# A change to a kernel

A Trainium2 kernel in raw Bass. Each change is traced through the code before it is run; then its result is given, and at the end why.

## The inputs

From the reference program:

~~~python
kernel_name = 'mk_flamingo_gated_d1_seqx_r4_503bc7'
~~~

The reference program's inputs, by name, type and shape:

~~~text
x: float32 [16, 256, 256]
ctx_1024: float32 [16, 120, 256]
g_xattn: float32 [1]
g_ffn: float32 [1]
L0_xattn_fm_w: float32 [16, 16]
L0_xattn_fm_b: float32 [16]
L0_xattn_fc_w: float32 [256, 512]
L0_xattn_fc_b: float32 [256]
L0_ffn_gate_query: float32 [16, 256]
L0_ffn_log_temp: float32 []
L0_ffn_w1: float32 [16, 256, 1024]
L0_ffn_b1: float32 [16, 1024]
L0_ffn_w2: float32 [16, 1024, 256]
L0_ffn_b2: float32 [16, 256]
~~~

## The kernel

This version passes the check below. Parts that the changes do not touch are left out, as marked.

~~~python
from contextlib import ExitStack
import numpy as np
import concourse.bass as bass
from concourse import mybir
F32 = mybir.dt.float32
F32R = mybir.dt.float32r
I32 = mybir.dt.int32
U32 = mybir.dt.uint32
ALU = mybir.AluOpType
ACT = mybir.ActivationFunctionType
AX = mybir.AxisListType.X
P = 128
B, N, D = 16, 256, 256
KC = 120
HEADS, HD = 16, 16
EXP = 2 * HD
HG = P // EXP
G = HEADS // HG
T = N // P
KD = D // P
E, FF = 16, 1024
M = FF // P
CAP = int(512 * 2.0 / E)
# ... lines 24 to 27 left out
class Arena:
    def __init__(self, nc, start, end):
        self.nc, self.at, self.end = nc, start, end
    def take(self, name, shape, dt=F32):
        size = 4 * int(np.prod(shape[1:]))
        size += -size % 32
        assert self.at + size <= self.end, (name, self.at + size, self.end)
        tensor = self.nc.alloc_sbuf_tensor_at(name, shape, dt, offset=self.at)
        self.at += size
        return tensor
# ... lines 38 to 44 left out
RAW = 4
# ... lines 46 to 61 left out
        at, count = ROUND_AT[n], IN_ROUND[n]
# ... lines 63 to 94 left out
    at, left = ROUND_AT[-1], M * RAW - ROUND_AT[-1]
# ... lines 96 to 106 left out
    at = M * e + m
# ... lines 108 to 118 left out
    at = 4 * (i - SINKHORN_AT) + c - 1
    return (at // 2, at % 2) if 0 <= at < 2 * SINKHORN else (None, None)
def uses(order, kinds):
    table = {}
    for i in ITERATIONS:
        for step, part, offset, c in order:
            n, phase = sinkhorn(i, c)
            if step in ("to_n", "to_e"):
                if phase == ("to_e", "to_n").index(step) and (n > 0 or phase == 1):
                    table[step, 0, n] = len(table)
            elif 0 <= i + offset < B:
                table[step, part, i + offset] = len(table)
    for step, part, b in window_steps():
        if step in kinds and (step not in ("fc", "logits") or in_a(b, part) == (order is A_ORDER)):
            table[step, part, b] = len(table)
    return table
# ... lines 135 to 139 left out
def attention_and_routing(nc, dram, keep, dying, live, arena):
    with ExitStack() as ctx:
        sb = arena.take
        def sb2(name, shape, dt=F32):
            return [arena.take(f"{name}{h}", shape, dt) for h in range(2)]
        def ps(name):
            return ctx.enter_context(nc.psum_tensor(name, [P, 512], F32))
        def sem(name):
            return ctx.enter_context(nc.semaphore(name))
        ident, logits = keep["ident"], keep["logits"]
# ... lines 150 to 174 left out
        router_w = sb("router_w", [P, KD, E])
        neg_half = sb("neg_half", [P, T])
        eps = sb("eps", [P, T])
        x_in = [dying.take(f"x_in{r}", [P, T, D]) for r in range(NX)]
        ctx_in = [dying.take(f"ctx_in{r}", [KC, D]) for r in range(NX)]
        xn = dying.take("xn", [P, T, D])
        xcT = dying.take("xcT", [P, KD, N + KC])
        xc_hi = dying.take("xc_hi", [P, KD, N + KC], F32R)
        xc_lo = dying.take("xc_lo", [P, KD, N + KC], F32R)
        feat = [dying.take(f"feat{r}", [P, G, N + KC]) for r in range(NF)]
        probT = [dying.take(f"probT{h}", [KC, HG, 2 * N]) for h in range(2)]
        v = [dying.take(f"v{p}", [KC, G * P]) for p in range(2)]
        max_rows = [dying.take(f"max_rows{p}", [P, N], F32R) for p in range(2)]
        x_bias = [live.take(f"x_bias{r}", [P, T, D]) for r in range(NB)]
        attn_raw = [live.take(f"attn_raw{p}", [P, G, N]) for p in range(2)]
        attnT = [live.take(f"attnT{p}", [P, G, N]) for p in range(2)]
        x1_out = [live.take(f"x1_out{p}", [P, T, D]) for p in range(2)]
# ... lines 192 to 204 left out
        x2T = sb("x2T", [P, KD * P])
# ... lines 206 to 226 left out
        tanh_f, slot_row, consts, b1 = (keep[n] for n in ("tanh_f", "slot_row", "consts", "b1"))
        w_in, w_hi, w_lo, stash = (keep[n] for n in ("w_in", "w_hi", "w_lo", "stash"))
        x_rows, x_hi, x_lo = (keep[n] for n in ("x_rows", "x_hi", "x_lo"))
# ... lines 230 to 262 left out
        xT_ps = score_ps[0]
# ... lines 264 to 282 left out
        e_max, e_shift, e_exp, e_sum, e_log, e_done = (per_half("e_" + n) for n in ("max", "shift", "exp", "sum", "log", "done"))
# ... lines 284 to 290 left out
        rows_in = [sem(f"rows_in{p}") for p in range(2)]
# ... lines 292 to 301 left out
        def wide(small):
# ... lines 303 to 318 left out
        def _(sp):
# ... lines 320 to 348 left out
            def load_w1(u):
# ... lines 350 to 352 left out
                sp.dma_start(w1_part(m).rearrange("p (k f) -> p k f", k=KD),
                             dram["w1"][u // M * D:u // M * D + D, m * P:m * P + P].rearrange("(k p) f -> p k f", p=P)
                             ).then_inc(w1_in[m], 16)
            def load_w0(m):
# ... lines 357 to 361 left out
                sp.dma_start(w0_rows[r][:, 0:D].rearrange("p (k f) -> p k f", k=KD),
# ... lines 363 to 415 left out
        def _(pool):
            pool.memset(ident[:, :], 0.0).then_inc(zeroed, 1)
            pool.wait_ge(zeroed, 1)
            pool.affine_select(out=ident[:, :], in_=ident[:, :], compare_op=ALU.not_equal, fill=1.0, base=0,
# ... lines 420 to 449 left out
            def split_max(b, t):
# ... lines 451 to 456 left out
                pool.tensor_tensor(max_parts[t][:, :, G:2 * G], neg_max[t][:, :, :], max_parts[t][:, :, 0:G],
                                   ALU.subtract).then_inc(max_split, 1)
# ... lines 459 to 469 left out
            def split_w1_lo(u):
                p, m = u // M % 2, u % M
                pool.wait_ge(w1_hi_done, u + 1)
                pool.tensor_tensor(w1_lo[p][:, m, :], w1_part(m), w1_hi[p][:, m, :].bitcast(F32), ALU.subtract
                                   ).then_inc(w1_done, 1)
            def split_w0_lo(m):
                pool.wait_ge(w0_hi_done, m + 1)
                pool.tensor_tensor(w_lo[0][:, m, :], w0_rows[m % 2][:, :], w_hi[0][:, m, :].bitcast(F32), ALU.subtract
                                   ).then_inc(w0_done, 1)
            def split_hidden(m):
                pool.wait_ge(h_hi_done, m + 1)
                pool.tensor_tensor(h_lo[m % 4], hidden[m % 2], h_hi[m % 4].bitcast(F32), ALU.subtract).then_inc(h_done_pool, 1)
            def fetch_late(n):
                e, h = VISITS[n]
                pool.wait_ge(rows_turned, KD * RAW)
# ... lines 485 to 487 left out
                for t in range(T * 2):
                    pool.indirect_dma_start(
                        out=x_rows[n][t][:, :], out_offset=None, in_=keep["x2_rows"],
                        in_offset=bass.IndirectOffsetOnAxis(ap=slot_row[:, e, 4 * h + t:4 * h + t + 1], axis=0)
                    ).then_inc(keep["rows_in"][n], 16)
            def fetch_rows(e):
# ... lines 494 to 497 left out
                if e >= 2:
                    pool.wait_ge(rows_turned, KD * (e - 1))
                for t in range(T * 2):
                    pool.indirect_dma_start(
                        out=x_rows[e % 2][t][:, :], out_offset=None, in_=keep["x2_rows"][0:HALF * N, :],
                        in_offset=bass.IndirectOffsetOnAxis(ap=slot_row[:, e, t:t + 1], axis=0)
                    ).then_inc(rows_in[e % 2], 16)
# ... lines 505 to 550 left out
        def _(act):
# ... lines 552 to 558 left out
            act.activation(block_hi[:, :, :], block_w[:, :, :], ACT.Copy).then_inc(block_hi_done, 1)
# ... lines 560 to 566 left out
            def take_max(b, t, before):
                act.wait_ge(a_filled, A_USE["maxT", t, b] + 1 + before)
                act.activation(max_rows[b % 2][:, t * P:t * P + P], bank_a[:, 0:P], ACT.Copy).then_inc(a_emptied, 1)
            def take_ctx(b):
                act.wait_ge(a_filled, A_USE["cT", 0, b] + 1)
                act.activation(xcT[:, :, N:], bank_a[:, P:P + KD * KC].rearrange("p (k c) -> p k c", k=KD), ACT.Copy
                               ).then_inc(a_emptied, 1)
            def take_x(b):
                act.wait_ge(v_filled, V_USE["xnT", 0, b] + 1)
                act.activation(xcT[:, :, 0:N], value_ps[:, :].rearrange("p (k n) -> p k n", k=KD), ACT.Copy
                               ).then_inc(v_emptied, 1)
            def round_inputs(b):
                act.wait_ge(a_emptied, A_USE["cT", 0, b] + 1)
                act.wait_ge(v_emptied, V_USE["xnT", 0, b] + 1)
                act.activation(xc_hi[:, :, :], xcT[:, :, :], ACT.Copy).then_inc(xc_hi_done, 1)
# ... lines 582 to 586 left out
            def take_keys(b):
                act.wait_ge(b_filled, B_USE["v", 0, b] + 1)
                act.activation(v[b % 2][:, :], bank_b[0:KC, :], ACT.Copy).then_inc(b_emptied, 1)
            def take_values(b, h):
# ... lines 591 to 593 left out
                act.activation(attn_raw[b % 2][:, 2 * h:2 * h + 2, :], value_ps[:, :].rearrange("p (g n) -> p g n", n=N),
                               ACT.Copy).then_inc(v_emptied, 1)
            def take_x2(b, t):
                act.wait_ge(v_filled, V_USE["x2T", t, b] + 1)
                act.activation(x2T[:, :], value_ps[:, 0:KD * P], ACT.Copy).then_inc(v_emptied, 1)
# ... lines 599 to 619 left out
            def split_w1_hi(u):
# ... lines 621 to 624 left out
                act.activation(w1_hi[p][:, m, :], w1_part(m), ACT.Copy).then_inc(w1_hi_done, 1)
            def split_w0_hi(m):
# ... lines 627 to 631 left out
                act.activation(w_hi[0][:, m, :], w0_rows[m % 2][:, :], ACT.Copy).then_inc(w0_hi_done, 1)
            def activate(m):
# ... lines 634 to 641 left out
                act.activation(hidden[m % 2], stash[0][:, m, :], ACT.Gelu_apprx_tanh, bias=consts[:, 0, m:m + 1]
                               ).then_inc(gelu_done, 1)
                act.wait_ge(gelu_done, m + 1)
                act.activation(h_hi[m % 4], hidden[m % 2], ACT.Copy).then_inc(h_hi_done, 1)
            def round_rows(e, k):
                act.wait_ge(rows_turned, KD * e + k + 1)
                act.activation(x_hi[e % 2][:, k, :], xT_ps[:, :], ACT.Copy).then_inc(rows_hi_done, 1)
            def keep_raw(e, m):
# ... lines 650 to 653 left out
                act.activation(stash[e][:, m, :], hidden_ps[m % 2][:, :], ACT.Copy).then_inc(raw_kept[m % 2], 1)
# ... lines 655 to 742 left out
        def _(pe):
            def key_max(b, c, g):
                t, f = c // 2, feat[b % NF]
                for i, j in enumerate(PAIRS[c % 2]):
                    rows = slice(EXP * j, EXP * j + EXP)
# ... lines 748 to 751 left out
            def score(b, q, half):
                g, f = 2 * (q // 2) + half, feat[b % NF]
                for i, j in enumerate(PAIRS[q % 2]):
                    rows = slice(EXP * j, EXP * j + EXP)
                    pe.matmul(score_ps[i][0:KC, half * N:half * N + N], f[rows, g, N:], f[rows, g, 0:N],
                              start=True, stop=False)
            def less_max(b, q, half):
                g = 2 * (q // 2) + half
                for i, j in enumerate(PAIRS[q % 2]):
                    rows = slice(EXP * j, EXP * j + EXP)
# ... lines 762 to 765 left out
            def turn_to_n(h, n):
                pe.wait_ge(e_done[h], n + 1)
                if h == 1:
                    dst = to_n_b
                elif ("to_n", 0, n) in A_USE:
                    dst = to_n_a[0]
                    pe.wait_ge(a_emptied, A_USE["to_n", 0, n])
                else:
                    dst = to_n_a[1]
                    pe.wait_ge(v_emptied, V_USE["to_n", 0, n])
                flat = over_e_out[h][:, :, :].rearrange("p q e -> p (q e)")
                for t in range(T):
                    ins = pe.transpose(dst[:, t * P:t * P + P], flat[:, t * P:t * P + P], ident[:, :])
# ... lines 779 to 784 left out
            def turn_to_e(h, n):
# ... lines 786 to 788 left out
                for t in range(T):
                    ins = pe.transpose(to_e_ps[h][:, t * P:t * P + P], over_n[h][:, t * P:t * P + P], ident[:, :])
# ... lines 791 to 794 left out
            def turn_slots(h):
                pe.wait_ge(listed[h], 2)
                for k, twice in enumerate((at_twice, top_twice)):
                    ins = pe.transpose(slot_ps[h][:, k * P:k * P + P], twice[h][:, :, :].rearrange("p a c -> p (a c)"),
                                       ident[:, :])
                ins.then_inc(slots_turned[h], 1)
            def turn_rows(e, k):
                if e == 0 and k == 0:
                    pe.wait_ge(exp_done, 2 * 4 * B)
                if k == 0:
                    if e == RAW:
                        pe.wait_ge(keep["rows_in"][0], 64)
                    else:
                        pe.wait_ge(rows_in[e % 2], 64 * (e // 2 + 1))
                pe.wait_ge(rows_done, KD * e + k)
                for t in range(2 * T):
                    ins = pe.transpose(xT_ps[:, t * P:t * P + P], x_rows[e % 2][t][:, k * P:k * P + P], ident[:, :])
                ins.then_inc(rows_turned, 1)
            def raw_step(e, m):
                u = M * e + m
                pe.wait_ge(w1_done, u + 1)
                if m == 0:
                    pe.wait_ge(rows_done, KD * e + KD)
# ... lines 818 to 821 left out
                for n, (d, w, x) in enumerate((d, w, x) for d in range(KD)
                                              for w, x in ((w1_hi, x_hi), (w1_hi, x_lo), (w1_lo, x_hi))):
                    ins = pe.matmul(hidden_ps[m % 2][:, :], w[e % 2][:, m, d * P:d * P + P], x[e % 2][:, d, :],
                                    start=(n == 0), stop=(n == 3 * KD - 1))
# ... lines 826 to 853 left out
            def turn_max(b, t):
                pe.wait_ge(a_emptied, A_USE["maxT", t, b])
                pe.wait_ge(max_split, T * b + t + 1)
                pe.transpose(bank_a[:, 0:P], max_parts[t][:, :, :].rearrange("p j e -> p (j e)"), ident[:, :]
                             ).then_inc(a_filled, 1)
            def turn_ctx(b, after):
                pe.wait_ge(a_emptied, A_USE["cT", 0, b] - after)
                pe.wait_ge(x_loaded[b % NX], 32 * (b // NX + 1))
                for k in range(KD):
                    ins = pe.transpose(bank_a[:, P + k * KC:P + k * KC + KC], ctx_in[b % NX][:, k * P:k * P + P],
                                       ident[0:KC, 0:KC])
                ins.then_inc(a_filled, 1)
            def turn_x(b):
                pe.wait_ge(v_emptied, V_USE["xnT", 0, b])
                pe.wait_ge(xn_done, b + 1)
                for k in range(KD):
                    for t in range(T):
                        ins = pe.transpose(value_ps[:, k * N + t * P:k * N + t * P + P], xn[:, t, k * P:k * P + P],
                                           ident[:, :])
# ... lines 873 to 883 left out
            def turn_keys(b):
# ... lines 885 to 887 left out
                for g in range(G):
                    ins = pe.transpose(bank_b[0:KC, g * P:g * P + P], feat[b % NF][:, g, N:], ident[:, :])
                ins.then_inc(b_filled, 1)
            def values(b, h):
# ... lines 892 to 894 left out
                for half in range(2):
                    g = 2 * h + half
                    for j in range(HG):
                        rows = slice(EXP * j, EXP * j + EXP)
# ... lines 899 to 901 left out
            def sums(b, h):
# ... lines 903 to 906 left out
                for half in range(2):
                    g = 2 * h + half
                    for t in range(T):
                        for j in range(HG):
                            rows = slice(EXP * j, EXP * j + EXP)
# ... lines 912 to 915 left out
            def logits_of(bank):
                for k in range(KD):
                    ins = pe.matmul(bank[:, D:D + E], x2T[:, k * P:k * P + P], router_w[:, k, :],
                                    start=(k == 0), stop=(k == KD - 1))
                return ins
            def project(b, t):
                bank, filled, emptied, use = rows_bank("fc", b, t)
# ... lines 923 to 925 left out
                if there(b - 1) and with_fc(b - 1):
                    pe.wait_ge(v_emptied, V_USE["x2T", t, b - 1] + 1)
                    logits_of(bank)
                pe.wait_ge(normed, 2 * b + 2)
                pe.wait_ge(weights_in, 2 * 16)
                for g in range(G):
                    ins = pe.matmul(bank[:, 0:D], attnT[b % 2][:, g, t * P:t * P + P], fc_w[:, g, :],
                                    start=(g == 0), stop=(g == G - 1))
                ins.then_inc(filled, 1)
            def turn_x2(b, t):
                pe.wait_ge(v_emptied, V_USE["x2T", t, b])
                pe.wait_ge(x2_done, T * b + t + 1)
                for k in range(KD):
                    ins = pe.transpose(value_ps[:, k * P:k * P + P], x2[t][:, k * P:k * P + P], ident[:, :])
                ins.then_inc(v_filled, 1)
            def route(b, t):
                bank, filled, emptied, use = rows_bank("logits", b, t)
                pe.wait_ge(emptied, use)
                pe.wait_ge(v_emptied, V_USE["x2T", t, b] + 1)
                logits_of(bank).then_inc(filled, 1)
# ... lines 946 to 957 left out
            def warm_up(n):
                for _ in range(n):
                    pe.matmul(sum_ps[:, 0:P], ident[:, :], ident[:, :], start=True, stop=True)
# ... lines 961 to 1018 left out
            for step, part, b in window_steps():
# ... lines 1020 to 1028 left out
                elif step == "turn":
                    turn_rows(part, b)
# ... lines 1031 to 1036 left out
                elif step == "warm":
                    for _ in range(part):
                        pe.matmul(score_ps[1][:, 0:P], ident[:, :], ident[:, :], start=True, stop=True)
# ... lines 1040 to 1050 left out
        def _(dve):
# ... lines 1052 to 1062 left out
            def norm_x(b):
# ... lines 1064 to 1066 left out
                for t in range(T):
                    ins = dve.tensor_scalar(xn[:, t, :], x_in[b % NX][:, t, :], mean_var1[:, t, 0:1], rstd1[:, t:t + 1],
                                            ALU.subtract, ALU.mult)
                ins.then_inc(xn_done, 1)
            def split_inputs(b):
                dve.wait_ge(xc_hi_done, b + 1)
                dve.tensor_tensor(xc_lo[:, :, :], xcT[:, :, :], xc_hi[:, :, :].bitcast(F32), ALU.subtract
# ... lines 1074 to 1087 left out
            def scale_logits(bank, b, t):
                return dve.tensor_scalar(logits[:, t, b, :], bank[:, D:D + E], inv_temp[:, 0:1], None, ALU.mult)
            def add_attention(b, t):
                n, p = T * b + t + 1, b % 2
                bank, filled, emptied, use = rows_bank("fc", b, t)
# ... lines 1093 to 1096 left out
                if there(b - 1) and with_fc(b - 1):
                    scale_logits(bank, b - 1, t)
                dve.scalar_tensor_tensor(x1_out[p][:, t, :], bank[:, 0:D], tanh_x[:, 0:1], x_bias[b % NB][:, t, :],
# ... lines 1100 to 1105 left out
            def norm_x2(b, t):
# ... lines 1107 to 1110 left out
                dve.tensor_scalar(x2[t][:, :], x1_out[b % 2][:, t, :], mean_var2[t][:, 0:1], rstd2[t][:, 0:1],
                                  ALU.subtract, ALU.mult).then_inc(x2_done, 1)
            def take_logits(b, t):
                bank, filled, emptied, use = rows_bank("logits", b, t)
                dve.wait_ge(filled, use + 1)
                scale_logits(bank, b, t).then_inc(emptied, 1)
# ... lines 1117 to 1140 left out
            blocks = [P, 2 * HG, 2, HD]
            dve.tensor_tensor(block_w[:, :, :].rearrange("p w (h s e) -> p (w h) s e", h=HG, s=2),
                              map_rows[:, :].rearrange("p (j s e) -> p j s e", j=1, s=1).to_broadcast(blocks),
                              block_mask[:, :].rearrange("p (j s e) -> p j s e", s=1, e=1).to_broadcast(blocks),
# ... lines 1145 to 1147 left out
            dve.tensor_tensor(block_lo[:, :, :], block_w[:, :, :], block_hi[:, :, :].bitcast(F32), ALU.subtract
# ... lines 1149 to 1155 left out
            def route_shift(h, n):
                if n == 0:
# ... lines 1158 to 1165 left out
                    for t in range(T):
                        ins = dve.tensor_tensor(
                            over_e[h][:, HALF * t:HALF * t + HALF, :], logits[:, t, HALF * h:HALF * h + HALF, :],
                            wide(over_e_max[h][:, :])[:, HALF * t:HALF * t + HALF, :], ALU.subtract)
                    ins.then_inc(e_shift[h], 1)
                else:
# ... lines 1172 to 1177 left out
                    ins = dve.tensor_tensor(over_e[h][:, :, :], groups(to_e_ps[h]), wide(over_e_max[h][:, :]), ALU.subtract)
# ... lines 1179 to 1185 left out
            def route_out(h, n):
                dve.wait_ge(e_log[h], n + 1)
                dve.tensor_tensor(over_e_out[h][:, :, :], over_e[h][:, :, :], wide(over_e_log[h][:, :]), ALU.subtract
# ... lines 1189 to 1192 left out
            def take_to_n(n):
                if ("to_n", 0, n) in A_USE:
                    dve.wait_ge(a_filled, A_USE["to_n", 0, n] + 1)
                    src, left = to_n_a[0], a_emptied
                else:
                    dve.wait_ge(v_filled, V_USE["to_n", 0, n] + 1)
                    src, left = to_n_a[1], v_emptied
                dve.tensor_reduce(neg_top[0][:, :], src, AX, ALU.max, negate=True)
                dve.tensor_copy(over_n_in[:, :], src).then_inc(left, 1)
            def route_norm(h, n):
                dve.wait_ge(n_log[h], n + 1)
                dve.tensor_scalar(over_n[h][:, :], to_n_b if h == 1 else over_n_in[:, :], neg_top[h][:, 0:1],
                                  over_n_log[h][:, 0:1], ALU.add, ALU.subtract).then_inc(n_done[h], 1)
            def top_round(h, r):
                eight = slice(8 * r, 8 * r + 8)
# ... lines 1208 to 1222 left out
            def keep_slots(h):
                dve.wait_ge(slots_turned[h], 1)
                for u in range(2):
                    half = slice(CAP * u, CAP * u + CAP)
                    for k in range(2):
                        src = slot_ps[h][half, k * P:k * P + P].rearrange("p (t q e) -> p q e t", q=2, e=E)[:, u, :, :]
                        if k == 0:
                            dve.tensor_copy(slot_row[half, :, 4 * h:4 * h + 4], src)
                        else:
                            ins = dve.tensor_scalar(consts[half, :, M + 4 * h:M + 4 * h + 4], src,
                                                    tanh_f[half, 0:1], None, ALU.mult)
                ins.then_inc(slots_kept[h], 1)
            def split_rows(e, k):
                dve.wait_ge(rows_hi_done, KD * e + k + 1)
                dve.tensor_tensor(x_lo[e % 2][:, k, :], xT_ps[:, :], x_hi[e % 2][:, k, :].bitcast(F32), ALU.subtract
                                  ).then_inc(rows_done, 1)
            def split_hidden(m):
                dve.wait_ge(h_hi_done, m + 1)
                dve.tensor_tensor(h_lo[m % 4], hidden[m % 2], h_hi[m % 4].bitcast(F32), ALU.subtract).then_inc(h_done_dve, 1)
# ... lines 1242 to 1247 left out
            def number_rows():
# ... lines 1249 to 1256 left out
                dve.tensor_copy(consts[:, :, 0:M], b1[:, :].rearrange("p (e m) -> p e m", m=M))
# ... lines 1258 to 1286 left out
                        add_attention(i - 2, 0)
                    if phase == 1:
                        route_norm(0, n)
                    for r in top_rounds(i, c):
                        top_round(0, r)
                    if i == 1 and c == 0:
                        number_rows()
                    if i == B - 1 and c == 2:
                        list_slots(0)
            keep_slots(0)
            for step, part, b in window_steps():
                if step == "fc":
                    add_attention(b, part)
                elif step == "x2":
                    norm_x2(b, part)
                elif step == "logits":
                    take_logits(b, part)
                elif step == "sums":
                    invert_sums(b)
                elif step == "normed":
                    dve.wait_ge(recip_in[b % 2], 16 * HG * (b // 2 + 1))
                    dve.wait_ge(v_emptied, V_USE["values", 1, b] + 1)
                    dve.wait_ge(b_filled, B_USE["fc", 1, b - 2] + 1)
                    dve.tensor_tensor(attnT[b % 2][:, 2:4, :], attn_raw[b % 2][:, 2:4, :], recip_rows[b % 2][:, 2:4, :],
                                      ALU.mult).then_inc(normed, 1)
                elif step == "turn":
                    split_rows(part, b)
                elif step == "keep" and not kept_by_act(part, b):
                    keep_raw(part, b)
                elif step == "affinity":
                    for r in range(CAP // 8):
                        top_round(1, r)
                    list_slots(1)
                elif step == "slots":
                    keep_slots(1)
                elif step == "activate" and b >= 4:
                    split_hidden(b)
                elif step == "shift":
                    route_shift(1, part)
                elif step == "sum":
                    route_sum(1, part)
                    route_out(1, part)
                elif step == "to_n":
                    route_neg_top(part)
                elif step == "norm":
                    route_norm(1, part)
TS = E * CAP // 2 // P
HS = TS * P
HELD = 4
LAST_TILES = (0, 2, 1, 3)
def expert_steps():
    def a(e, ms):
        return [(e, 0, m) for m in ms]
    def b(e, ms):
        return [(e, 1, m) for m in ms]
    def in_turn(first, second):
        return [step for pair in zip(first, second) for step in pair]
    early, late, every = range(M // 2), range(M // 2, M), range(M)
    order = b(0, early)
    for e in range(1, RAW):
        order += in_turn(b(e - 1, late), a(e, early)) + in_turn(b(e, early), a(e, late))
    order += b(RAW - 1, late)
    for e in range(RAW, E):
        order += a(e, every) + b(e, every)
    return order
ORDER = expert_steps()
AT = {step: q for q, step in enumerate(ORDER)}
AT.update({(0, 0, m): m - M for m in range(M)})
FULL = [q for q, (e, h, _) in enumerate(ORDER) if h == 1 or e >= RAW]
FULL_NO = {q: f for f, q in enumerate(FULL)}
VISITS = [(e, h) for e in range(E) for h in range(2) if h == 1 or e >= RAW]
VISIT_NO = {visit: n for n, visit in enumerate(VISITS)}
LAST = {AT[e, h, M - 1]: (e, h) for e in range(E) for h in range(2)}
BIASED = {q + (2 if e < RAW else 3): (e, h) for q, (e, h) in LAST.items()}
def split_positions():
    table, at = {}, -1
    for e in range(1, E):
        free = AT[e - 2, 1, M - 1] if e >= 2 else -M
        for m in range(M):
            at = max(at + (1 if e == 1 and m < M // 2 else 2), free + 3)
# ... lines 1367 to 1377 stand in the diff
    w_in, w_loaded = keep["w_in"][m % W_RING], keep["w_loaded"][m % W_RING]
    sp.dma_start(w_in[:, 0:D].rearrange("p (k f) -> p k f", k=KD),
# ... lines 1380 to 1396 stand in the diff
    with ExitStack() as ctx:
        def sb2(name, shape, dt=F32):
            return [arena.take(f"{name}{h}", shape, dt) for h in range(2)]
        def sem(name):
# ... lines 1401 to 1417 stand in the diff
        w_hi_done, w_done = sem("w_hi_done"), sem("w_done")
        x_turned, x_hi_done, x_done = sem("x_turned"), sem("x_hi_done"), sem("x_done")
        hidden_done, gelu_done = sem("hidden_done"), sem("gelu_done")
        h_hi_done, h_done = sem("h_hi_done"), sem("h_done")
        out_added, biased, scaled = sem("out_added"), sem("biased"), sem("scaled")
        last_tiled, last_biased = sem("last_tiled"), sem("last_biased")
        scattered = [[sem(f"scattered{h}{t}") for t in range(TS)] for h in range(2)]
        block = ctx.enter_context(nc.Block())
        @block.sync
        def _(sp):
            def load_b2(e):
                if e >= 2:
                    sp.wait_ge(biased, 4 * e - 4)
                sp.dma_start(b2[e % 2][:, :], dram["b2"][e:e + 1, :].to_broadcast([P, D])).then_inc(b2_in[e % 2], 16)
            load_b2(0)
            for e in range(1, E):
                for m in range(M):
                    if e > 1 or m >= W_RING:
                        sp.wait_ge(w_done, w_no(e, m) + 1 - W_RING)
                        load_weights(sp, dram, keep, e, m)
                    if m == M // 2:
                        load_b2(e)
            for h in range(2):
                for t in range(TS):
                    sp.wait_ge(scattered[h][t], 16 * E)
        @block.gpsimd
        def _(pool):
            def split_w_lo(e, m):
                pool.wait_ge(w_hi_done, w_no(e, m) + 1)
                pool.tensor_tensor(w_lo[e % 2][:, m, :], w_in[m % W_RING][:, :], w_hi[e % 2][:, m, :].bitcast(F32),
                                   ALU.subtract).then_inc(w_done, 1)
# ... lines 1449 to 1455 stand in the diff
                        in_offset=bass.IndirectOffsetOnAxis(ap=slot_row[:, e, TS * h + t:TS * h + t + 1], axis=0)
                    ).then_inc(rows_in[n % 2], 16)
            def add_rows(e, h, tiles=range(TS)):
                n = 2 * e + h
                for i, t in enumerate(tiles):
                    pool.wait_ge(scaled, TS * n + i + 1)
                    if e > 0:
                        pool.wait_ge(scattered[h][t], 16 * e)
                    pool.indirect_dma_start(
                        out=dram["out"],
                        out_offset=bass.IndirectOffsetOnAxis(ap=slot_row[:, e, TS * h + t:TS * h + t + 1], axis=0),
                        in_=o_rows[h][t][:, :], in_offset=None, compute_op=ALU.add
                    ).then_inc(scattered[h][t], 16)
            for q, (e, h, m) in enumerate(ORDER):
                if m == 0 and (e, h) in VISIT_NO and VISIT_NO[e, h] + 2 < len(VISITS):
                    fetch_rows(VISIT_NO[e, h] + 2)
                if q in SPLITS:
                    split_w_lo(*SPLITS[q])
                if q in ADDS:
                    add_rows(*ADDS[q])
            add_rows(E - 1, 1, LAST_TILES)
        @block.scalar
        def _(act):
            def split_w_hi(e, m):
                act.wait_ge(w_loaded[m % W_RING], 32 * (w_no(e, m) // W_RING + 1))
                if e >= 2:
# ... lines 1482 to 1489 stand in the diff
                    if e > 0:
                        act.wait_ge(scattered[h][t], 16 * e)
                    act.activation(o_rows[h][t][:, :], o_sum[h][:, t * D:t * D + D], ACT.Copy,
                                   scale=consts[:, e, M + TS * h + t:M + TS * h + t + 1]).then_inc(scaled, 1)
            for q, (e, h, m) in enumerate(ORDER):
                if q >= 2:
                    act.wait_ge(h_done, q - 1)
                if q in FULL_NO:
                    f = FULL_NO[q]
                    act.wait_ge(hidden_done, f + 1)
                    act.activation(hidden[q % 2][:, :], hidden_ps[f % 2][:, :], ACT.Gelu_apprx_tanh,
                                   bias=consts[:, e, m:m + 1]).then_inc(gelu_done, 1)
                else:
                    act.activation(hidden[q % 2][:, :], stash[e][:, m, :], ACT.Gelu_apprx_tanh,
                                   bias=consts[:, e, m:m + 1]).then_inc(gelu_done, 1)
                if q >= 4:
                    act.wait_ge(out_added, q - 3)
                act.wait_ge(gelu_done, q + 1)
                act.activation(h_hi[q % 4][:, :], hidden[q % 2][:, :], ACT.Copy).then_inc(h_hi_done, 1)
                if q in TURNS:
                    round_x(*TURNS[q])
                if q in SCALES:
                    scale_out(*SCALES[q])
                if q in SPLITS:
                    split_w_hi(*SPLITS[q])
            for n, t in enumerate(LAST_TILES):
                act.wait_ge(last_biased, n + 1)
                act.wait_ge(scattered[1][t], 16 * (E - 1))
                act.activation(o_rows[1][t][:, :], o_sum[1][:, t * D:t * D + D], ACT.Copy,
                               scale=consts[:, E - 1, M + TS + t:M + TS + t + 1]).then_inc(scaled, 1)
        @block.vector
# ... lines 1521 to 1528 stand in the diff
                    dve.wait_ge(out_added, AT[e, h, M - 1] + 1)
                dve.wait_ge(b2_in[e % 2], 16 * (e // 2 + 1))
                if e > 0:
                    dve.wait_ge(scaled, TS * (n - 2) + TS)
                for i in range(2):
                    dve.tensor_tensor(o_sum[h][:, 512 * i:512 * i + 512].rearrange("p (t d) -> p t d", d=D),
                                      out_ps[h][i][:, :].rearrange("p (t d) -> p t d", d=D),
                                      b2[e % 2][:, :].rearrange("p (t d) -> p t d", t=1).to_broadcast([P, 2, D]),
                                      ALU.add).then_inc(biased, 1)
            for q in range(len(ORDER)):
                dve.wait_ge(h_hi_done, q + 1)
                dve.tensor_tensor(h_lo[q % 4][:, :], hidden[q % 2][:, :], h_hi[q % 4][:, :].bitcast(F32), ALU.subtract
                                  ).then_inc(h_done, 1)
                if q in BIASED:
# ... lines 1543 to 1548 stand in the diff
                dve.wait_ge(last_tiled, n + 1)
                dve.tensor_tensor(o_sum[1][:, t * D:t * D + D], out_ps[1][t // 2][:, (t % 2) * D:(t % 2) * D + D],
# ... lines 1551 to 1564 stand in the diff
                if e > 0:
                    pe.wait_ge(w_done, w_no(e, m) + 1)
                if m == 0 and n > 0:
                    pe.wait_ge(x_done, KD * n)
                if f >= 2:
                    pe.wait_ge(gelu_done, FULL[f - 2] + 1)
                for i, (d, w, x) in enumerate((d, w, x) for d in range(KD)
                                              for w, x in ((w_hi, x_hi), (w_hi, x_lo), (w_lo, x_hi))):
                    ins = pe.matmul(hidden_ps[f % 2][:, :], w[e % 2][:, m, d * P:d * P + P], x[n % 2][:, d, :],
                                    start=(i == 0), stop=(i == 3 * KD - 1))
                ins.then_inc(hidden_done, 1)
            def out_tile(q, t):
                e, h, m = ORDER[q]
                for i, (x, w) in enumerate(((h_hi, w_hi), (h_hi, w_lo), (h_lo, w_hi))):
                    ins = pe.matmul(out_ps[h][t // 2][:, (t % 2) * D:(t % 2) * D + D],
                                    x[q % 4][:, t * P:t * P + P], w[e % 2][:, m, D:2 * D],
                                    start=(m == 0 and i == 0 and t % 2 == 0), stop=(m == M - 1 and i == 2),
                                    skip_group_check=True)
                return ins
            def out_step(q):
                e, h, m = ORDER[q]
                pe.wait_ge(h_done, q + 1)
                if e > 0 and q not in FULL_NO:
                    pe.wait_ge(w_done, w_no(e, m) + 1)
                if m == 0 and e > 0:
                    pe.wait_ge(biased, 2 * (2 * e + h) - 2)
                for t in range(TS):
                    ins = out_tile(q, t)
                ins.then_inc(out_added, 1)
            for q in range(len(ORDER)):
                if q in FULL_NO:
# ... lines 1596 to 1603 stand in the diff
                for q in range(len(ORDER) - HELD, len(ORDER)):
                    if n == 0:
                        pe.wait_ge(h_done, q + 1)
                    ins = out_tile(q, t)
                ins.then_inc(last_tiled, 1)
def flamingo_layer(nc, dram):
    start = nc.sbuf_base + -nc.sbuf_base % 32
    tables = Arena(nc, start, nc.sbuf_usable_end)
    keep = {
        "ident": tables.take("ident", [P, P]),
        "tanh_f": tables.take("tanh_f", [P, 1]),
        "spare_dve": tables.take("spare_dve", [P, 1]),
        "logits": tables.take("logits", [P, T, B, E]),
        "slot_row": tables.take("slot_row", [P, E, 2 * TS], I32),
        "consts": tables.take("consts", [P, E, M + 2 * TS]),
        "b1": tables.take("b1", [P, E * M]),
        "w_in": [tables.take(f"w_in{i}", [P, 2 * D]) for i in range(W_RING)],
        "x2_rows": dram["x1"].rearrange("r (t d) -> (r t) d", t=T),
    }
# ... lines 1623 to 1629 stand in the diff
    live_at = tables.at
    w0_hi, w0_lo = (tables.take(n, [P, M, 2 * D], F32R) for n in ("w_hi0", "w_lo0"))
    keep["w_hi"], keep["w_lo"] = [w0_hi, w1_hi], [w0_lo, w1_lo]
    live = Arena(nc, live_at, tables.at)
    rest = tables.at
    with ExitStack() as ctx:
        keep["first_banks"] = [ctx.enter_context(nc.psum_tensor(f"first_bank{i}", [P, 512], F32)) for i in range(2)]
        keep["w_loaded"] = [ctx.enter_context(nc.semaphore(f"w_loaded{r}")) for r in range(W_RING)]
        keep["rows_in"] = [ctx.enter_context(nc.semaphore(f"late_rows_in{p}")) for p in range(2)]
        attention_and_routing(nc, dram, keep, dying, live, Arena(nc, rest, nc.sbuf_usable_end))
        experts(nc, dram, keep, Arena(nc, rest, nc.sbuf_usable_end))
def kernel(**inputs):
    import concourse.bacc as bacc
    from concourse.bass_utils import run_bass_kernel_spmd
    def a(name):
        return np.asarray(inputs[name])
    arrays = {
        "x": a("x").reshape(B * N, D),
        "ctx": a("ctx_1024").reshape(B * KC, D),
        "g_xattn": a("g_xattn").reshape(1),
        "g_ffn": a("g_ffn").reshape(1),
        "fm_wT": np.tile(a("L0_xattn_fm_w").T, (P // HD, 1)),
        "fm_b": np.tile(a("L0_xattn_fm_b").reshape(HD, 1), (P // HD, 1)),
        "fc_wT": a("L0_xattn_fc_w").T,
        "fc_b": a("L0_xattn_fc_b"),
        "gate_queryT": a("L0_ffn_gate_query").T,
        "log_temp": a("L0_ffn_log_temp").reshape(1),
        "w1": a("L0_ffn_w1").reshape(E * D, FF),
        "b1": a("L0_ffn_b1").reshape(E * M, P).T,
        "w2": a("L0_ffn_w2").reshape(E * FF, D),
        "b2": a("L0_ffn_b2"),
    }
    arrays = {f"in_{n}": np.ascontiguousarray(v) for n, v in arrays.items()}
    nc = bacc.Bacc("TRN2", target_bir_lowering=False, num_devices=1)
    dram = {n[3:]: nc.dram_tensor(n, v.shape, mybir.dt.from_np(v.dtype), kind="ExternalInput").ap()
            for n, v in arrays.items()}
    dram["x1"] = nc.dram_tensor("x1_scratch", (B * P, T * D), F32, kind="Internal").ap()
    dram["slot_index"] = nc.dram_tensor("slot_index_scratch", (B * E, CAP), F32, kind="Internal").ap()
    dram["out"] = nc.dram_tensor("out_x", (B * N, D), F32, kind="ExternalOutput").ap()
    flamingo_layer(nc, dram)
    result = run_bass_kernel_spmd(nc, [arrays], core_ids=[0])
    return result.results[0]["out_x"].reshape(B, N, D)
~~~

## The check

Each version is built for the chip and then run in the instruction-level simulator with its race detector on. The run must end, and the outputs must be finite and agree with the reference within bounds. A version can fail by a data race, a semaphore race, a deadlock, NaN or inf, wrong values, a read of memory that it has not written, or a refusal by the build. The simulator fills memory that was never written with NaN and refuses most reads of bytes that still belong to an earlier tile.

## Change 1, to the kernel above

~~~diff
--- before.py
+++ after.py
@@ -1367,11 +1367,22 @@
             table[at] = (e, m)
     return table
 def turn_positions():
-    table = {}
+    rounds, blocks = {}, {}
     for n, (e, h) in enumerate(VISITS[:-1]):
+        at = [AT[e, h, m] for m in range(M)]
+        if n == 0:
+            shares, first_round = ((at[0], 4), (at[1], 4), (at[2], 4), (at[3], 4)), 4
+        else:
+            before = [AT[(*VISITS[n - 1], m)] for m in range(M)]
+            shares = ((before[5], 2), (before[6], 3), (before[7], 3), (at[0], 3), (at[1], 3), (at[2], 2))
+            first_round = 3
         for k in range(KD):
-            table[AT[e, h, 2 * k + 1]] = (n + 1, k)
-    return table
+            rounds[at[first_round + k]] = (n + 1, k)
+        done = 0
+        for q, share in shares:
+            blocks[q] = (n + 1, range(done, done + share))
+            done += share
+    return rounds, blocks
 def w_no(e, m):
     return M * (e - 1) + m
 def load_weights(sp, dram, keep, e, m):
@@ -1380,17 +1391,17 @@
                  dram["w1"][e * D:e * D + D, m * P:m * P + P].rearrange("(k p) f -> p k f", p=P)).then_inc(w_loaded, 16)
     sp.dma_start(w_in[:, D:2 * D], dram["w2"][e * FF + m * P:e * FF + m * P + P, :]).then_inc(w_loaded, 16)
 SPLITS = split_positions()
-TURNS = turn_positions()
+TURNS, BLOCKS = turn_positions()
 def scale_positions():
     taken, scales, adds = set(SPLITS) | set(TURNS), {}, {}
     for q in sorted(LAST):
         for part in range(2):
-            at = q + 5 + part
+            at = q + 6 + part
             if LAST[q][0] < RAW:
                 at = next(p for p in range(q + 4, q + 16) if p not in taken)
                 taken.add(at)
             scales[at] = (*LAST[q], part)
-        adds[max(at + 1, q + 7)] = LAST[q]
+        adds[max(at + 1, q + 8)] = LAST[q]
     return scales, adds
 SCALES, ADDS = scale_positions()
 def experts(nc, dram, keep, arena):
@@ -1401,17 +1412,17 @@
             return ctx.enter_context(nc.semaphore(name))
         def bank(name):
             return ctx.enter_context(nc.psum_tensor(name, [P, 512], F32))
-        ident, slot_row, consts = keep["ident"], keep["slot_row"], keep["consts"]
+        slot_row, consts = keep["slot_row"], keep["consts"]
         w_in, w_hi, w_lo, stash = (keep[n] for n in ("w_in", "w_hi", "w_lo", "stash"))
         x_rows, x_hi, x_lo = (keep[n] for n in ("x_rows", "x_hi", "x_lo"))
         hidden = sb2("hidden", [P, HS])
         h_hi = [arena.take(f"h_hi{i}", [P, HS], F32R) for i in range(4)]
         h_lo = [arena.take(f"h_lo{i}", [P, HS], F32R) for i in range(4)]
+        xT = arena.take("xT", [P, KD, HS])
         b2 = sb2("b2", [P, D])
         o_sum = sb2("o_sum", [P, 2 * 512])
         o_rows = [[arena.take(f"o_rows{h}{t}", [P, D]) for t in range(TS)] for h in range(2)]
         hidden_ps = [bank(f"ex_hidden_ps{i}") for i in range(2)]
-        xT_ps = [bank(f"ex_xT_ps{k}") for k in range(KD)]
         out_ps = [keep["first_banks"], [bank(f"out_ps1{i}") for i in range(2)]]
         w_loaded, rows_in = keep["w_loaded"], keep["rows_in"]
         b2_in = [sem(f"b2_in{i}") for i in range(2)]
@@ -1449,7 +1460,7 @@
             def fetch_rows(n):
                 e, h = VISITS[n]
                 if n >= 3:
-                    pool.wait_ge(x_turned, KD * (n - 3) + KD)
+                    pool.wait_ge(x_turned, 4 * 4 * (n - 2))
                 for t in range(TS):
                     pool.indirect_dma_start(
                         out=x_rows[n % 2][t][:, :], out_offset=None, in_=keep["x2_rows"],
@@ -1482,8 +1493,8 @@
                     act.wait_ge(out_added, AT[e - 2, 1, M - 1] + 1)
                 act.activation(w_hi[e % 2][:, m, :], w_in[m % W_RING][:, :], ACT.Copy).then_inc(w_hi_done, 1)
             def round_x(n, k):
-                act.wait_ge(x_turned, KD * (n - 1) + k + 1)
-                act.activation(x_hi[n % 2][:, k, :], xT_ps[k][:, :], ACT.Copy).then_inc(x_hi_done, 1)
+                act.wait_ge(x_turned, 4 * 4 * n)
+                act.activation(x_hi[n % 2][:, k, :], xT[:, k, :], ACT.Copy).then_inc(x_hi_done, 1)
             def scale_out(e, h, part):
                 for t in range(2 * part, 2 * part + 2):
                     act.wait_ge(biased, 2 * (2 * e + h) + part + 1)
@@ -1521,8 +1532,18 @@
         def _(dve):
             def split_x_lo(n, k):
                 dve.wait_ge(x_hi_done, KD * (n - 1) + k + 1)
-                dve.tensor_tensor(x_lo[n % 2][:, k, :], xT_ps[k][:, :], x_hi[n % 2][:, k, :].bitcast(F32), ALU.subtract
+                dve.tensor_tensor(x_lo[n % 2][:, k, :], xT[:, k, :], x_hi[n % 2][:, k, :].bitcast(F32), ALU.subtract
                                   ).then_inc(x_done, 1)
+            def turn_blocks(n, some):
+                src = keep["x_wide"][n % 2][:, :, :].rearrange("p t (k f) -> p t k f", k=KD)
+                dst = xT[:, :, :].rearrange("p k (t s) -> p t k s", t=TS)
+                for ij in some:
+                    i, j = slice(32 * (ij // 4), 32 * (ij // 4) + 32), slice(32 * (ij % 4), 32 * (ij % 4) + 32)
+                    if ij == 0:
+                        dve.wait_ge(rows_in[n % 2], 64 * (n // 2 + 1))
+                        if n >= 2:
+                            dve.wait_ge(x_done, KD * (n - 1))
+                    dve.transpose(dst[j, :, :, i], src[i, :, :, j]).then_inc(x_turned, 1)
             def add_b2(e, h):
                 n = 2 * e + h
                 if AT[e, h, M - 1] >= 0:
@@ -1543,6 +1564,8 @@
                     add_b2(*BIASED[q])
                 if q - 1 in TURNS:
                     split_x_lo(*TURNS[q - 1])
+                if q in BLOCKS:
+                    turn_blocks(*BLOCKS[q])
             dve.wait_ge(b2_in[1], 16 * (E // 2))
             dve.wait_ge(scaled, TS * (2 * E - 3) + TS)
             for n, t in enumerate(LAST_TILES):
@@ -1551,14 +1574,6 @@
                                   b2[1][:, :], ALU.add).then_inc(last_biased, 1)
         @block.tensor
         def _(pe):
-            def turn_rows(n, k):
-                if k == 0:
-                    pe.wait_ge(rows_in[n % 2], 64 * (n // 2 + 1))
-                if n >= 2:
-                    pe.wait_ge(x_done, KD * (n - 2) + k + 1)
-                for t in range(TS):
-                    ins = pe.transpose(xT_ps[k][:, t * P:t * P + P], x_rows[n % 2][t][:, k * P:k * P + P], ident[:, :])
-                ins.then_inc(x_turned, 1)
             def hidden_step(q):
                 e, h, m = ORDER[q]
                 n, f = VISIT_NO[e, h], FULL_NO[q]
@@ -1596,8 +1611,6 @@
                     hidden_step(q)
                 if 2 <= q < len(ORDER) - HELD + 2:
                     out_step(q - 2)
-                if q in TURNS:
-                    turn_rows(*TURNS[q])
             for n, t in enumerate(LAST_TILES):
                 if n >= 2:
                     pe.wait_ge(last_biased, n - 1)
@@ -1623,7 +1636,8 @@
     stash_at = tables.at
     keep["stash"] = [tables.take(f"stash{e}", [P, M, HS]) for e in range(RAW)]
     dying = Arena(nc, stash_at, tables.at)
-    keep["x_rows"] = [[tables.take(f"x_rows{p}{t}", [P, D]) for t in range(TS)] for p in range(2)]
+    keep["x_wide"] = [tables.take(f"x_rows{p}", [P, TS, D]) for p in range(2)]
+    keep["x_rows"] = [[wide[:, t, :] for t in range(TS)] for wide in keep["x_wide"]]
     for name in ("x_hi", "x_lo"):
         keep[name] = [tables.take(f"ex_{name}{p}", [P, KD, HS], F32R) for p in range(2)]
     w1_hi, w1_lo = (tables.take(n, [P, M, 2 * D], F32R) for n in ("w_hi1", "w_lo1"))
~~~

### Trace

1. Hunks in order.
 - `turn_positions` now returns `rounds` (ACT/DVE rounding) and `blocks` (DVE transposes) instead of one table.
 - `BLOCKS` is added. `scale_positions` moves from `q + 5 + part` to `q + 6 + part`, and from `q + 7` to `q + 8`.
 - `ident` is dropped in `experts`. SBUF `xT` [P, 2, 512] is added, and the two `xT_ps` PSUM banks go.
 - `fetch_rows` waits `x_turned` at `4 * 4 * (n - 2)`.
 - `round_x` waits `4 * 4 * n` and reads `xT`.
 - `split_x_lo` reads `xT`. The new `turn_blocks` waits on `rows_in` and `x_done`, and increments `x_turned` once per block.
 - The DVE loop calls `turn_blocks` after `split_x_lo`.
 - PE `turn_rows` and its call go, with their waits on `rows_in` and `x_done`.
 - `x_rows` becomes slices of `x_wide` [P, TS, D].

2. Constants: KD = 2, M = 8, TS = 4 (16·64/2/128 = 4; CAP = int(512·2/16) = 64), RAW = 4. `VISITS` begins (0,1), (1,1), (2,1), (3,1), (4,0), (4,1). `ORDER` begins `b(0, early)` at q = 0..3. Then `in_turn(b(0, late), a(1, early))` gives (0,1,4) at 4, (1,0,0) at 5, (0,1,5) at 6, (1,0,1) at 7, (0,1,6) at 8 and (0,1,7) at 10. Next come (1,1,0) at 12, (1,1,1) at 14, (1,1,2) at 16, (1,1,3) at 18, (1,1,4) at 20 and (1,1,5) at 22.

3. Are the transposes legal and do they land correctly? `src[i, :, :, j]` is [32, 4, 2, 32] with steps 256, 128, 1. `dst[j, :, :, i]` is [32, 4, 2, 32] with steps 128, 512, 1. Element (p in i, t, k, f in j) should land at partition f, column t·128 + p of half k, which is what a 32×32 block transpose does. The Trainium skill's VectorE page gives the DVE transpose as 32×32 blocks into SBUF, and each innermost run is exactly one block. There is one SBUF input, so the two-input quadrant hazard does not arise. The sixteen `ij` cover all 4×4 quadrant pairs, and the shares sum to 4+4+4+4 = 16 and 2+3+3+3+3+2 = 16.

4. Are the `x_turned` counts right? There are sixteen increments per target n, starting from n = 1, so 16·n means targets 1..n are turned. `round_x(n, k)` waits exactly that. `fetch_rows(n)` overwrites `x_rows[n % 2]`, last read by target n − 2, and waits 16·(n − 2). Both counts agree.

5. With PE out of the turn, what keeps ACT from writing `x_hi[n % 2]` while PE still reads it for visit n − 2? At a TURNS position q, ACT has already passed `act.wait_ge(hidden_done, f + 1)` for a step of visit n − 1. The Trainium skill's TensorE page says matmuls complete in program order, so visit n − 2 is finished. `split_x_lo` follows through `x_hi_done`. That wait on `hidden_done` closes it.

6. Can `xT` be overwritten too early? Block `ij == 0` waits `x_done` at `KD * (n - 1)`, meaning both halves of target n − 1 have been split, after ACT's rounding reads. As protection this is sufficient. The remaining question is whether the awaited increments are issued on DVE ahead of that wait, since `x_done` is raised only by DVE's own `split_x_lo`.

7. Run `turn_positions` by hand.
 - Index n = 0: `at` = [0, 1, 2, 3, 4, 6, 8, 10] and `first_round` = 4. So `rounds[4] = (1, 0)` and `rounds[6] = (1, 1)`. Blocks of target 1 are at q = 0..3.
 - Index n = 1: `before` is visit 0, so `before[5]` = 6, giving `blocks[6] = (2, range(0, 2))`; then 8, 10, 12, 14, 16. `first_round` = 3 gives rounds at 18 and 20.
 - Index n = 2: `before[5]` = 22.

8. Walk DVE through q = 4..7.
 - q = 4: `q - 1` = 3 is not in TURNS, and 4 is not in BLOCKS.
 - q = 5: 4 is in TURNS, so `split_x_lo(1, 0)` runs and `x_done` becomes 1.
 - q = 6: `h_hi_done` ≥ 7 and the hidden split. Then `q - 1` = 5 is not in TURNS, since the rounds are at 4 and 6, so there is no split. 6 is in BLOCKS, so `turn_blocks(2, range(0, 2))` is called. `ij == 0` waits `rows_in[0]` ≥ 128, which `fetch_rows(2)` at q = 0 supplies. Then, as n = 2, it waits `x_done` ≥ KD·1 = 2.
 - q = 7: `split_x_lo(1, 1)` would raise `x_done` to 2.

 The wait at q = 6 precedes on the same queue the only instruction that can satisfy it.

9. Could anything else supply the second count? `x_done` is a fresh semaphore of `experts`, and its only printed increment is in `split_x_lo`, called only from `if q - 1 in TURNS`. ACT's `round_x(1, 1)` raises `x_hi_done`, a different semaphore. DVE therefore stops at q = 6. `h_done` stops at 7, so ACT stalls at q = 8 on `h_done` ≥ 7 + 1 or soon after, and PE and Pool follow.

10. Is the general case also broken? For target 3, rounds of target 2 are at 18 and 20, the splits at 19 and 21, and blocks start at 22, so that order holds. In the consecutive region, rounds at `at[3]`, `at[4]` put the last split at `at[5]`, the same trip as `before[5]`, where `split_x_lo` is written ahead of `turn_blocks`. Only the first visit, with `first_round` = 4, fails.

11. Other places. `xT` adds 4 KiB per partition to the experts arena; the total cannot be formed from the printed lines. The (15,0) add falls at q + 8 = the last position, so it is still issued. `wide[:, t, :]` keeps two-dimensional indexing in `x_rows`.

12. Weighing: the self-wait at q = 6 is certain on every schedule, being pure queue order on one engine. No data fault was found ahead of it. The forecast is a deadlock on DVE, waiting for `x_done` to reach 2 while it holds 1. A build refusal for space is the only lesser alternative.

Verdict before the run: it deadlocks (chance of passing: 2 in 100).

### Result

The version deadlocked.

~~~text
DeadlockException: Deadlock detected!
simulate(): machine quiescent with 20 timeline(s) still parked — deadlock:
  core 0 I-11522: parked on SemWait { wait: SyncWait { sync_type: semaphore, id: 230, ant_name: Some("x_done"), wait_mode: sem_ge_imm, wait_value: Some(2), wait_reg: None }, receive_overhead_ns: 7 }
  core 0 I-12878: parked on SemWait { wait: SyncWait { sync_type: semaphore, id: 234, ant_name: Some("h_done"), wait_mode: sem_ge_imm, wait_value: Some(8), wait_reg: None }, receive_overhead_ns: 12 }
  core 0 I-7610: parked on SemWait { wait: SyncWait { sync_type: semaphore, id: 227, ant_name: Some("w_done"), wait_mode: sem_ge_imm, wait_value: Some(7), wait_reg: None }, receive_overhead_ns: 0 }
[cut]
~~~

## Trying a fix

Step 8 found it: I-11522 is DVE's `x_done` wait for 2 at q = 6, ahead of `split_x_lo(1, 1)` at 7. `first_round` = 4 set it off. A repair must finish target 1's splits earlier; 3 puts its rounds at 3 and 4.

~~~diff
--- before.py
+++ after.py
@@ -1372,5 +1372,5 @@
         at = [AT[e, h, m] for m in range(M)]
         if n == 0:
-            shares, first_round = ((at[0], 4), (at[1], 4), (at[2], 4), (at[3], 4)), 4
+            shares, first_round = ((at[0], 4), (at[1], 4), (at[2], 4), (at[3], 4)), 3
         else:
             before = [AT[(*VISITS[n - 1], m)] for m in range(M)]
~~~

The splits now run at q = 5 at the latest, so `x_done` is 2 before q = 6. ACT's round at q = 3 waits for 16 blocks, which DVE issues on the same trip; ACT raises `h_hi_done` to 4 before waiting, so no new cycle forms. The first scale positions move to 6 and 8, and their add to 9. The remaining risk is a value or race fault that the deadlock hid in later visits. Chance of passing: 85 in 100.

The patched version passed the check.

The run confirms that the deadlock is gone and that no other fault shows in the check; the patched version was not run on a chip. The patch cures the fault: the `x_done` wait stays, and target 1's second split moves from q = 7 to q = 5. It gives up ACT's trip of slack before rounding. "16 blocks, which DVE issues on the same trip" is inexact: q = 3 issues the last four. "A repair must finish target 1's splits earlier" is too strict: starting target 2's blocks at q = 7 or later would also put the second split ahead of the wait, since `split_x_lo` is written ahead of `turn_blocks` in a trip.

## Why change 1 failed

A wait on an engine's own queue can be met only by increments issued ahead of it, unless another engine raises the semaphore. The rule comes from the code's one DVE stream and from the Trainium skill's tensor engine page, which calls ACT/DVE strict FIFO. Before the change PE's `turn_rows` waited on `x_done`, half by half, so DVE stayed free to split. A chip would hang too (not run).

The trace in hindsight. The forecast was right. Step 8 decided it, on numbers from step 7, and the message confirms the wait. Step 9 has one loose detail: "ACT stalls at q = 8 on `h_done` ≥ 7 + 1 or soon after". ACT waits `h_done` ≥ q - 1, so at q = 8 it needs 7, which is met; the wait for 8 stands at q = 9. Step 11 left the space total open because the arena lines are not all printed; the run reached simulation, so the build did not refuse it. The patched version passed, which bears out step 10's reading that the later visits are in order.

To carry over. When work that waits on a semaphore moves to the engine that also raises it, walk that engine's issue order through every kind of trip, the irregular first ones included, and check that each wait comes after those of the engine's own increments that it needs.
